# A change to a kernel

A Trainium2 kernel in raw Bass. Each change is traced through the code before it is run; then its result is given, and at the end why.

## The inputs

From the reference program:

~~~python
kernel_name = 'mk_adaln_d1_jaxref_r2_370ba4'
~~~

The reference program's inputs, by name, type and shape:

~~~text
L0_attn_x: float32 [8, 2048, 512]
L0_attn_time_decay: float32 [512]
L0_attn_time_first: float32 [512]
L0_attn_Wk: float32 [512, 512]
L0_attn_Wv: float32 [512, 512]
L0_attn_Wr: float32 [512, 512]
L0_attn_Wo: float32 [512, 512]
L0_attn_ln_gamma: float32 [512]
L0_attn_ln_beta: float32 [512]
L0_ffn_router_w0: float32 [512, 32]
L0_ffn_wg0: float32 [32, 512, 256]
L0_ffn_wu0: float32 [32, 512, 256]
L0_ffn_wd0: float32 [32, 256, 512]
L0_ffn_router_w1: float32 [512, 32]
L0_ffn_wg1: float32 [32, 512, 256]
L0_ffn_wu1: float32 [32, 512, 256]
L0_ffn_wd1: float32 [32, 256, 512]
L0_c: float32 [8, 512]
L0_wmod: float32 [512, 3072]
~~~

## The kernel

This version passes the check below. Parts that the changes do not touch are left out, as marked.

~~~python
from contextlib import ExitStack
import concourse.bass as bass
import concourse.mybir as mybir
P = 128
F32 = mybir.dt.float32
F32R = mybir.dt.float32r
BF16 = mybir.dt.bfloat16
U32 = mybir.dt.uint32
ALU = mybir.AluOpType
ACT = mybir.ActivationFunctionType
AX_X = mybir.AxisListType.X
EPS = 1e-5
TT = 512
TJ = TT // P
# ... lines 15 to 18 left out
OUTP, RANK, BACKT, LOGIT, FRONTT = 3, 7, 14, 19, 22
# ... lines 20 to 28 left out
    for sem, value in waits:
# ... lines 30 to 60 left out
def build(nc, x, vec, wkvr, wo, rw, wex, cT, wmod, out):
    B, T, C = x.shape
    N = B * T
    KC = C // P
    STEPS = N // TT
    SPB = T // TT
    G, E = 2, rw.shape[1] // 2
    GE = G * E
    H = 256
    WROW = KC * 2 * H + (H // P) * C
    ROWS = GE * N // P
    TILES = 2 * N // P + E
    SLOTS = G * TILES
    COLS = -(-SLOTS // P)
    assert SPB == 4 and KC == 4 and C == BANK and TILES % 8 == 0 and N % P == 0 and E == B * 4
# ... lines 76 to 78 left out
    h2g_d = nc.dram_tensor("h2g_d", (N + 2 * P, 2 * C), F32, kind="Internal").ap()
    list_d = nc.dram_tensor("list_d", ((ROWS + 1) * P, 2), F32, kind="Internal").ap()
    wsp_d = nc.dram_tensor("wsp_d", (GE * P, 2 * WROW), F32, kind="Internal").ap()
    with ExitStack() as whole:
        ident = whole.enter_context(nc.sbuf_tensor("ident", [P, P], F32))
# ... lines 84 to 89 stand in the diff
def stage_a(nc, L):
# ... lines 91 to 96 stand in the diff
    with ExitStack() as ctx:
        def sb(name, shape, dt=F32):
            return ctx.enter_context(nc.sbuf_tensor(name, shape, dt))
        def sem(name):
            return nc.alloc_semaphore(name)
        xin = sb("xin", [P, 4, TJ, C])
        hb = sb("hb", [P, TJ, C])
# ... lines 104 to 116 left out
        kv = sb("kv", [P, TT])
        wk = sb("wk", [P, TT])
        aa = sb("aa", [P, 2, TT])
        sTh = sb("sTh", [P, KC, TT], F32R)
        sTl = sb("sTl", [P, KC, TT], F32R)
# ... lines 122 to 129 stand in the diff
        i8 = sb("i8", [P, R, 8], U32)
        ixf = sb("ixf", [P, R, 2])
        nm = sb("nm", [P, R])
        d2 = sb("d2", [P, R])
        e2 = sb("e2", [P, R])
        den = sb("den", [P, R])
        hit = sb("hit", [P, 2, R, E])
        hits = sb("hits", [P, TJ, GE], BF16)
        qq = sb("qq", [P, TJ, GE])
        slf = sb("slf", [P, 2, R])
        mod = sb("mod", [P, 5, C])
        iota = sb("iota", [P, E])
# ... lines 142 to 149 left out
        half = sb("half", [P, TJ])
        stf, mvf, vaf, rsf = sb("stf", [P, TJ, 6]), sb("mvf", [P, TJ, 2]), sb("vaf", [P, TJ]), sb("rsf", [P, TJ])
        nmg = sb("nmg", [P, TJ])
        stg, mvg, vag, rsg = sb("stg", [P, TJ, 6]), sb("mvg", [P, TJ, 2]), sb("vag", [P, TJ]), sb("rsg", [P, TJ])
        stb, mvb, vab, rsb = sb("stb", [P, TJ, 6]), sb("mvb", [P, TJ, 2]), sb("vab", [P, TJ]), sb("rsb", [P, TJ])
        setup(nc, L, locals())
# ... lines 156 to 158 left out
        listed, zeroed = sem("listed"), sem("zeroed")
        stg_in = [sem(f"stg_in{i}") for i in range(4)]
        stg_out = [sem("stg_out0"), sem("stg_out1")]
        scattered = [sem("scattered0"), sem("scattered1")]
# ... lines 163 to 195 left out
        def bank(s, q):
            return ps[:, (s * GROUPS + q) % NBANK, :]
# ... lines 198 to 223 left out
        def _(sp):
# ... lines 225 to 243 left out
            def load_mod(b, first, n, sem_):
# ... lines 245 to 256 left out
            def stage_in(b, j):
# ... lines 258 to 261 left out
                if j in WO_PART:
                    k = WO_PART[j]
                    sp.dma_start(sraw[:, j % 4], L["wo"][k * P:(k + 1) * P, :]).then_inc(stg_in[j % 4], 16)
# ... lines 265 to 303 left out
            sp.dma_start(rows, pattern.unsqueeze(1).to_broadcast([P, ROWS // (8 * P), 8 * P * 2])).then_inc(listed, 16)
            sp.dma_start(list_d[ROWS * P:(ROWS + 1) * P, :].rearrange("n c -> (n c)").unsqueeze(0),
                         pattern[0:1, 0:2 * P]).then_inc(listed, 16)
# ... lines 307 to 332 left out
        def _(pe):
            def split3(o, lh, ll, rh, rl, first, last):
                nc.tensor.matmul(o, lh, rh, start=first, stop=False)
                nc.tensor.matmul(o, lh, rl, start=False, stop=False)
                return nc.tensor.matmul(o, ll, rh, start=False, stop=last)
            def project(b, s, dc, parts=(0, 1, 2)):
                d = slice(dc * P, (dc + 1) * P)
                for w in parts:
                    q = PROJ[dc][w]
                    bank_free(pe, b, s, q)
                    for k in range(KC):
                        if dc == 0 and w == 0:
                            pe.wait_ge(x_split, cnt(b, s, 4, k + 1))
                        last = split3(bank(s, q), wTh[:, w, k, d], wTl[:, w, k, d],
                                      xTh[:, k, :], xTl[:, k, :], k == 0, k == KC - 1)
                    last.then_inc(proj_done, 1)
            def back(b, s):
                pe.wait_ge(h2_ready, cnt(b, s - 1, 4, 4))
                for k in range(KC):
                    bank_free(pe, b, s, BACKT + k)
                    for j in range(TJ):
                        last = nc.tensor.transpose(bank(s, BACKT + k)[:, j * P:(j + 1) * P],
                                                   h2[:, j, k * P:(k + 1) * P], ident[:])
                    last.then_inc(backT_done, 1)
            def logits(b, s):
                bank_free(pe, b, s, LOGIT)
                pe.wait_ge(h2T_copied, cnt(b, s - 1, 4, 4))
                for j in range(TJ):
                    for k in range(KC):
                        last = nc.tensor.matmul(bank(s, LOGIT)[:, j * GE:(j + 1) * GE],
                                                h2T[:, k, j * P:(j + 1) * P], rws[:, k, :],
                                                start=(k == 0), stop=(k == KC - 1))
                last.then_inc(logit_done, 1)
            def front(b, s):
                pe.wait_ge(z_ready, cnt(b, s + 1, 4, 4))
                for k in range(KC):
                    bank_free(pe, b, s, FRONTT + k)
                    for j in range(TJ):
                        last = nc.tensor.transpose(bank(s, FRONTT + k)[:, j * P:(j + 1) * P],
                                                   hb[:, j, k * P:(k + 1) * P], ident[:])
                    last.then_inc(frontT_done, 1)
            def output(b, s):
# ... lines 375 to 377 left out
                for j in range(TJ):
                    t = slice(j * P, (j + 1) * P)
                    bank_free(pe, b, s, OUTP + j)
                    for k in range(KC):
                        last = split3(bank(s, OUTP + j), sTh[:, k, t], sTl[:, k, t],
                                      woh[:, k, :], wol[:, k, :], k == 0, k == KC - 1)
                    last.then_inc(out_done, 1)
            def ranks(b, s):
                bank_free(pe, b, s, RANK)
                pe.wait_ge(hits_ready, cnt(b, s - 2, 1, 1))
                o = bank(s, RANK)
                for j in range(TJ):
                    for i in range(j):
                        nc.tensor.matmul(o[:, j * GE:(j + 1) * GE], oneb[:], hits[:, i, :], start=(i == 0), stop=False)
                    nc.tensor.matmul(o[:, j * GE:(j + 1) * GE], tri[:], hits[:, j, :], start=(j == 0), stop=True)
                for j in range(TJ):
                    last = nc.tensor.matmul(o[:, TJ * GE:(TJ + 1) * GE], oneb[:], hits[:, j, :],
                                            start=(j == 0), stop=(j == TJ - 1))
                last.then_inc(rank_done, 1)
            def step(b, s, first):
                project(b, s, 0)
                if not (first and s == 0):
                    output(b, s)
                if not (first and s < 2):
                    ranks(b, s)
                project(b, s, 1)
                project(b, s, 2)
                if not (first and s == 0):
                    back(b, s)
                project(b, s, 3, (0,))
                if not (first and s == 0):
                    logits(b, s)
                project(b, s, 3, (1, 2))
                front(b, s)
            front(0, -1)
            for s in range(4):
                step(0, s, True)
# ... lines 415 to 422 stand in the diff
        @block.scalar
        def _(act):
            def chunk_k(b, s, dc):
                act.wait_ge(proj_done, cnt(b, s, 12, 3 * dc + 1))
# ... lines 427 to 448 left out
            def soften(b, s):
# ... lines 450 to 453 left out
                for r in range(R):
                    nc.scalar.activation(lgt[:, r, :], lgt[:, r, :], ACT.Exp, bias=nm[:, r:r + 1],
                                         accum_out=den[:, r:r + 1]).then_inc(exped, 1)
            def turned(b, s):
                for k in range(KC):
                    act.wait_ge(backT_done, cnt(b, s - 1, 4, k + 1))
                    wait(act, logit_done, cnt(b, s - 2, 1, 1))
                    if k == 0 and isinstance(b, int) and b == 0 and s == 1:
                        act.wait_ge(listed, 32)
                    nc.scalar.copy(h2T[:, k, :], bank(s, BACKT + k)).then_inc(h2T_copied, 1)
            def logits(b, s):
# ... lines 465 to 467 left out
                nc.scalar.copy(lgt[:].rearrange("p r e -> p (r e)"), bank(s, LOGIT)[:, 0:R * E]).then_inc(lg_copied, 1)
            def normed(b, s):
                act.wait_ge(g_nm, cnt(b, s + 1, 1, 1))
                for j in range(TJ):
# ... lines 472 to 478 left out
            def step(b, s, first):
                back_too = not (first and s == 0)
# ... lines 481 to 483 left out
                if not (first and s < 2):
# ... lines 485 to 520 left out
        def _(pool):
# ... lines 522 to 525 left out
            def receive(b, s, dc):
                pool.wait_ge(wkv_ready, cnt(b, s, 4, dc + 1))
                pool.wait_ge(r_sig, cnt(b, s, 4, dc + 1))
                nc.gpsimd.tensor_tensor(sg[:, dc % 2, :], sg[:, dc % 2, :], aa[:, dc % 2, :], ALU.mult
                                        ).then_inc(s_ready, 1)
            def scale_wo(b, j):
# ... lines 532 to 534 left out
                nc.gpsimd.tensor_tensor(sraw[:, j % 4], sraw[:, j % 4], mod[:, GA, :], ALU.mult).then_inc(wo_scaled, 1)
# ... lines 536 to 549 left out
            def scatter(b, s, first, last):
                if first == 0:
                    if isinstance(b, int) and b == 0 and s == 0:
                        pool.wait_ge(listed, 32)
                    gate(pool, (slot_ready, cnt(b, s, 1, 1)), (w_ready, cnt(b, s, 2, 2)), (id_ready, cnt(b, s, 1, 1)))
                for i in range(first, last):
                    nc.gpsimd.indirect_dma_start(
                        out=list_d, out_offset=bass.IndirectOffsetOnAxis(ap=sidx[:, s % 2, i:i + 1], axis=0),
                        in_=pairs[:, s % 2, i, :], in_offset=None).then_inc(scattered[s % 2], 16)
            def step(b, s, first):
                old = not (first and s < 2)
# ... lines 561 to 567 left out
                if not (first and s == 0):
                    rstd(b_var, vab, h2_ready, rsb, b_rstd, b, s - 1)
                if old:
                    scatter(b, s - 2, 0, 4)
                stage_lo(b, at + 2)
                receive(b, s, 1)
                if old:
                    scatter(b, s - 2, 4, 6)
                lo(b, s, 1)
                stage_lo(b, at + 3)
                if old:
                    scatter(b, s - 2, 6, 9)
                receive(b, s, 2)
                if old:
                    scatter(b, s - 2, 9, 11)
                stage_lo(b, at + 4)
                lo(b, s, 2)
                if old:
                    scatter(b, s - 2, 11, 16)
# ... lines 587 to 589 left out
                stage_lo(b, at + 6)
            rstd(f_var, vaf, h_ready, rsf, f_rstd, 0, 0)
            rstd(g_var, vag, z_ready, rsg, g_rstd, 0, 0)
            for s in range(4):
                step(0, s, True)
# ... lines 595 to 605 stand in the diff
            def norm_front(b, s, part):
                u = s % 4
                if part == 0:
                    dve.wait_ge(x_in[u], 16 * (b + s // 4 + 1) if isinstance(b, int) else b * 16 + (s // 4 + 1) * 16)
                    for j in range(TJ):
                        wait(dve, f_aggr, cnt(b, s - 1, 4, 4))
                        V.bn_stats(stf[:, j, :], xin[:, u, j, :]).then_inc(f_stats, 1)
                    for j in range(TJ):
# ... lines 614 to 618 left out
                    V.tensor_scalar(vaf[:], mvf[:, :, 1], EPS, None, ALU.add).then_inc(f_var, 1)
                elif part == 1:
# ... lines 621 to 624 left out
                    for j in range(TJ):
                        V.scalar_tensor_tensor(out=hb[:, j, :], in0=xin[:, u, j, :], scalar=mvf[:, j, 0:1],
                                               in1=mod[:, CA1, :], op0=ALU.subtract, op1=ALU.mult).then_inc(h_half, 1)
                elif part == 2:
                    dve.wait_ge(f_rstd, cnt(b, s, 1, 1))
                    for j in range(TJ):
                        dve.wait_ge(h_half, cnt(b, s, 4, j + 1))
                        V.scalar_tensor_tensor(out=hb[:, j, :], in0=hb[:, j, :], scalar=rsf[:, j:j + 1],
                                               in1=mod[:, SA, :], op0=ALU.mult, op1=ALU.add).then_inc(h_ready, 1)
                    for j in range(TJ):
# ... lines 635 to 637 left out
                    for j in range(TJ):
# ... lines 639 to 643 left out
                    V.tensor_scalar(vag[:], mvg[:, :, 1], EPS, None, ALU.add).then_inc(g_var, 1)
                else:
                    dve.wait_ge(g_rstd, cnt(b, s, 1, 1))
                    wait(dve, z_ready, cnt(b, s - 1, 4, 4))
                    V.scalar_tensor_tensor(out=nmg[:], in0=mvg[:, :, 0], scalar=-1.0, in1=rsg[:],
                                           op0=ALU.mult, op1=ALU.mult).then_inc(g_nm, 1)
# ... lines 650 to 654 left out
            def chunk(b, s, dc):
# ... lines 656 to 659 left out
                V.scalar_tensor_tensor(out=kv[:], in0=bank(s, PROJ[dc][1]), scalar=bias[:, 1, dc:dc + 1],
                                       in1=kb[:], op0=ALU.add, op1=ALU.mult).then_inc(kv_ready, 1)
# ... lines 662 to 669 left out
                V.scalar_tensor_tensor(out=wk[:], in0=kv[:], scalar=gs[:, dc, s:s + 1],
                                       in1=pw[:, dc, :], op0=ALU.mult, op1=ALU.mult).then_inc(wk_ready, 1)
                dve.wait_ge(wk_ready, cnt(b, s, 4, dc + 1))
                dve.wait_ge(carry, cnt(b, s, 4, dc + 1))
                V.tensor_tensor_scan(cs[:, 1:TT + 1], ones[:, 0:1].to_broadcast([P, TT]), wk[:],
                                     cs[:, 0:1], ALU.mult, ALU.add).then_inc(scan, 1)
# ... lines 676 to 678 left out
                V.scalar_tensor_tensor(out=aa[:, u, :], in0=kv[:], scalar=tfc[:, dc:dc + 1],
                                       in1=cs[:, 0:TT], op0=ALU.mult, op1=ALU.add).then_inc(wkv_ready, 1)
            def residual(b, s):
                u = s % 4
                for j in range(TJ):
                    dve.wait_ge(out_done, cnt(b, s, 4, j + 1))
                    V.tensor_tensor(xin[:, u, j, :], bank(s + 1, OUTP + j), xin[:, u, j, :],
                                    ALU.add).then_inc(x1_ready, 1)
# ... lines 687 to 689 left out
                for j in range(TJ):
# ... lines 691 to 695 left out
                V.tensor_scalar(vab[:], mvb[:, :, 1], EPS, None, ALU.add).then_inc(b_var, 1)
            def modulate(b, s):
# ... lines 698 to 701 left out
                for j in range(TJ):
                    V.scalar_tensor_tensor(out=h2[:, j, :], in0=xin[:, s % 4, j, :], scalar=mvb[:, j, 0:1],
                                           in1=mod[:, CB1, :], op0=ALU.subtract, op1=ALU.mult).then_inc(h2_half, 1)
                dve.wait_ge(b_rstd, cnt(b, s, 1, 1))
                for j in range(TJ):
                    dve.wait_ge(h2_half, cnt(b, s, 4, j + 1))
                    V.scalar_tensor_tensor(out=h2[:, j, :], in0=h2[:, j, :], scalar=rsb[:, j:j + 1],
                                           in1=mod[:, SB, :], op0=ALU.mult, op1=ALU.add).then_inc(h2_ready, 1)
            def topk(b, s):
                for r in range(R):
# ... lines 712 to 715 left out
                for r in range(R):
# ... lines 717 to 719 left out
                V.tensor_scalar(nm[:], m8[:, :, 0], -1.0, None, ALU.mult).then_inc(top_kept, 1)
# ... lines 721 to 728 left out
                V.tensor_tensor(hit[:], iota[:].unsqueeze(1).unsqueeze(1).to_broadcast([P, 2, R, E]),
                                ixf[:].rearrange("p r k -> p k r").unsqueeze(3).to_broadcast([P, 2, R, E]),
# ... lines 731 to 733 left out
                V.tensor_tensor(hits[:].rearrange("p j e -> p (j e)"), hit[:, 0].rearrange("p r e -> p (r e)"),
                                hit[:, 1].rearrange("p r e -> p (r e)"), ALU.add).then_inc(hits_ready, 1)
            def place(b, s):
                u = s % 2
                o = bank(s + 2, RANK)
                dve.wait_ge(rank_done, cnt(b, s, 1, 1))
                wait(dve, base_moved, cnt(b, s - 1, 1, 1))
                wait(dve, at_hit, cnt(b, s - 1, 1, 1))
                V.tensor_tensor(qq[:], o[:, 0:TJ * GE].rearrange("p (j e) -> p j e", j=TJ),
                                base[:].unsqueeze(1).to_broadcast([P, TJ, GE]), ALU.add).then_inc(rank_read, 1)
                dve.wait_ge(rank_read, cnt(b, s, 1, 1))
                V.tensor_tensor(base[:], o[:, TJ * GE:(TJ + 1) * GE], base[:], ALU.add).then_inc(base_moved, 1)
                dve.wait_ge(base_moved, cnt(b, s, 1, 1))
                V.tensor_tensor(hit[:].rearrange("p k r e -> p k (r e)"), hit[:].rearrange("p k r e -> p k (r e)"),
                                qq[:].rearrange("p j e -> p (j e)").unsqueeze(1).to_broadcast([P, 2, R * E]),
                                ALU.mult).then_inc(at_hit, 1)
                dve.wait_ge(at_hit, cnt(b, s, 1, 1))
                wait(dve, slot_ready, cnt(b, s - 1, 1, 1))
                V.tensor_reduce(slf[:], hit[:], AX_X, ALU.add).then_inc(at_sum, 1)
                dve.wait_ge(exped, cnt(b, s, 9, 9))
                wait(dve, scattered[u], dcnt(b, s - 2, 16))
                wv = pairs[:, u, :, 1].rearrange("p (r k) -> p r k", k=2)
                V.reciprocal(wv[:, :, 0], den[:]).then_inc(w_ready, 1)
                dve.wait_ge(w_ready, cnt(b, s, 2, 1))
                V.tensor_tensor(wv[:, :, 1], e2[:], wv[:, :, 0], ALU.mult).then_inc(w_ready, 1)
                V.tensor_scalar(pairs[:, u, :, 0], pairs[:, u, :, 0], 2.0 * TT, None, ALU.add).then_inc(id_ready, 1)
                dve.wait_ge(at_sum, cnt(b, s, 1, 1))
                V.tensor_copy(sidx[:, u, :].rearrange("p (r k) -> p k r", k=2), slf[:]).then_inc(slot_ready, 1)
            def step(b, s, first):
                norm_front(b, s + 1, 1)
                if not (first and s < 2):
# ... lines 765 to 767 left out
                if not (first and s == 0):
                    residual(b, s - 1)
                norm_front(b, s + 1, 3)
                if not (first and s < 2):
                    place(b, s - 2)
                if not (first and s == 0):
# ... lines 774 to 781 left out
            split_x(0, -1)
            norm_front(0, 1, 0)
            for s in range(4):
                step(0, s, True)
            with dve.Fori(1, B) as b:
# ... lines 787 to 794 stand in the diff
def setup(nc, L, A):
    B, KC, C, E, GE = L["B"], L["KC"], L["C"], L["E"], L["GE"]
    ps, ident = L["ps"], L["ident"]
    names = ("xin", "hb", "wTh", "wTl", "pw", "gs", "kb", "kv", "wk", "h2", "rws", "iota", "ones", "tri",
             "oneb", "bias", "tdc", "tfc", "gmc", "btc", "half", "hit", "h2T", "pairs", "mod", "aa", "sg")
    (xin, hb, wTh, wTl, pw, gs, kb, kv, wk, h2, rws, iota, ones, tri,
     oneb, bias, tdc, tfc, gmc, btc, half, hit, h2T, pairs, mod, aa, sg) = (A[n] for n in names)
# ... lines 802 to 809 left out
    with ExitStack() as ctx:
        def sem(name):
            return nc.alloc_semaphore(name)
# ... lines 813 to 820 left out
        block = ctx.enter_context(nc.Block())
        @block.sync
        def _(sp):
            for i, t in enumerate((tdc, tfc, gmc, btc)):
                sp.dma_start(t[:], L["vec"][i]).then_inc(small_in, 16)
            sp.dma_start(aa[:, 0, 0:KC * B], L["cT"]).then_inc(small_in, 16)
            for w in range(3):
                sp.dma_start(raw[w], L["wkvr"][w].rearrange("(k p) d -> p k d", p=P)).then_inc(raw_in[w], 16)
            for i in range(6):
                if i >= 3:
                    sp.wait_ge(modded, i - 2)
                sp.dma_start(wm[i % 3], L["wmod"][:, i * C:(i + 1) * C].rearrange("(k p) d -> p k d", p=P)
                             ).then_inc(wm_in[i % 3], 16)
            sp.dma_start(rws[:], L["rw"].rearrange("(k p) e -> p k e", p=P)).then_inc(rw_in, 16)
            for i, r in enumerate(ORDER):
                sp.wait_ge(row_done, i + 1)
                sp.dma_start(L["mod_d"][:, r * C:(r + 1) * C], mrow[i]).then_inc(mod_out, 16)
# ... lines 838 to 840 left out
        def _(pool):
            g = nc.gpsimd
            g.memset(ident[:], 0.0).then_inc(filled, 1)
# ... lines 844 to 850 left out
            g.iota(pattern[:, :, :, 0], [[0, 8], [1, P]], base=L["N"], channel_multiplier=0,
                   allow_small_or_imprecise_dtypes=True)
            ids = pairs[:].rearrange("p u (j k) c -> p u j k c", j=TJ)[:, :, :, :, 0]
            for u in range(2):
                g.iota(ids[:, u], [[P, TJ], [0, 4]], base=(u - 2) * TT, channel_multiplier=1,
# ... lines 856 to 861 stand in the diff
                            pattern=[[-1, P]], channel_multiplier=1)
            g.affine_select(out=tri[:], in_=tri[:], compare_op=ALU.is_gt, fill=0.0, base=0,
                            pattern=[[1, P]], channel_multiplier=-1)
        @block.scalar
        def _(act):
# ... lines 867 to 874 left out
        def _(pe):
            for w in range(3):
# ... lines 877 to 879 left out
                for dc in range(KC):
                    for k in range(KC):
                        at = w * KC + dc
                        last = nc.tensor.matmul(ps[:, 6, at:at + 1], raw[w][:, k, dc * P:(dc + 1) * P],
                                                btc[:, k:k + 1], start=(k == 0), stop=(k == KC - 1))
                last.then_inc(biased, 1)
            pe.wait_ge(silu, 1)
            for i in range(6):
                pe.wait_ge(wm_in[i % 3], 16 * (i // 3 + 1))
                for k in range(KC):
                    last = nc.tensor.matmul(ps[0:B, i, :], csil[:, k, :], wm[i % 3][:, k, :],
                                            start=(k == 0), stop=(k == KC - 1))
                last.then_inc(modded, 1)
        @block.vector
        def _(dve):
            V = nc.vector
            n = [0]
            def link(ins):
                n[0] += 1
                ins.then_inc(chain, 1)
                dve.wait_ge(chain, n[0])
            dve.wait_ge(sig, 3)
            V.tensor_tensor(csil, cin, csig, ALU.mult).then_inc(silu, 1)
            for w in range(3):
                dve.wait_ge(raw_in[w], 16)
                dve.wait_ge(biased, w + 1)
                for k in range(KC):
                    V.tensor_scalar(raw[w][:, k, :], raw[w][:, k, :], gmc[:, k:k + 1], None,
                                    ALU.mult).then_inc(scaled, 1)
            V.tensor_copy(bias[:].rearrange("p w k -> p (w k)"), ps[:, 6, 0:3 * KC])
# ... lines 910 to 914 left out
            link(V.tensor_copy(tdn, tdc[:]))
            m = 1
            while m < TT:
                V.tensor_tensor(pw[:, :, m:2 * m], pw[:, :, 0:m], tdn.unsqueeze(2).to_broadcast([P, KC, m]),
                                ALU.mult).then_inc(chain, 1)
                n[0] += 1
                dve.wait_ge(chain, n[0])
                link(V.tensor_tensor(tdn, tdn, tdn, ALU.mult))
                m *= 2
            for i in range(3):
                link(V.tensor_tensor(gs[:, :, i + 1:i + 2], gs[:, :, i:i + 1], tdn.unsqueeze(2), ALU.mult))
            for i, r in enumerate(ORDER):
                dve.wait_ge(modded, i + 1)
                p = ps[0:B, i, :]
                if r in (SA, SB):
                    V.tensor_copy(mrow[i], p).then_inc(row_done, 1)
                elif r in (CA1, CB1):
                    V.tensor_scalar(mrow[i], p, 1.0, None, ALU.add).then_inc(row_done, 1)
                else:
                    sign, size = kv[0:B, :], wk[0:B, :]
                    link(V.tensor_scalar(size, p, -1.0, None, ALU.mult))
                    link(V.tensor_tensor(size, size, p, ALU.max))
                    link(V.tensor_scalar(size, size, 0.25, 0.5 if r == GBH else 1.0, ALU.max, ALU.mult))
                    link(V.tensor_scalar(sign, p, 0.0, 2.0, ALU.is_ge, ALU.mult))
                    V.scalar_tensor_tensor(out=mrow[i], in0=sign, scalar=-1.0, in1=size, op0=ALU.add,
                                           op1=ALU.mult).then_inc(row_done, 1)
                    dve.wait_ge(row_done, i + 1)
def stage_c(nc, L):
# ... lines 943 to 948 stand in the diff
    W = 4
    RING = 8
    NIT = SLOTS // 8
    PER = TILES // W
    with ExitStack() as ctx:
        def sb(name, shape, dt=F32):
            return ctx.enter_context(nc.sbuf_tensor(f"c_{name}", shape, dt))
        def sem(name):
            return ctx.enter_context(nc.semaphore(f"c_{name}"))
        cntu = sb("cntu", [P, GE], U32)
        tiles = sb("tiles", [P, GE])
# ... lines 960 to 966 stand in the diff
        lane = sb("lane", [P, COLS], U32)
        deep = sb("deep", [P, COLS])
        place = sb("place", [P, COLS])
        past = sb("past", [P, COLS, GE])
        ended = sb("ended", [P, COLS, GE])
        eidx = sb("eidx", [P, COLS])
# ... lines 973 to 976 left out
        rowu = sb("rowu", [P, COLS], U32)
        lists = sb("lists", [P, COLS, P, 2])
        idx = sb("idx", [P, COLS * P], U32)
        ws = sb("ws", [P, COLS * P])
        eord = sb("eord", [1, COLS * P], U32)
        cand = sb("cand", [P, COLS, P])
        tmax = sb("tmax", [P, COLS])
        before = sb("before", [1, COLS * P])
        odd = sb("odd", [P, COLS * P])
        must = sb("must", [1, COLS * P], U32)
# ... lines 987 to 992 left out
        hTh = sb("hTh", [P, 2, HC, P], F32R)
        hTl = sb("hTl", [P, 2, HC, P], F32R)
        yo = sb("yo", [P, 4, C])
        wc = sb("wc", [P, 4])
# ... lines 997 to 1002 stand in the diff
        xT_done, gu_done, hT_done, y_done = sem("xT_done"), sem("gu_done"), sem("hT_done"), sem("y_done")
        x_hi, x_lo, silu, h_ready, h_hi, h_lo = (sem(n) for n in ("x_hi", "x_lo", "silu", "h_ready", "h_hi", "h_lo"))
        wc_ready, y_ready, added = sem("wc_ready"), sem("y_ready"), [sem("added0"), sem("added1")]
        t_max, t_must = sem("t_max"), sem("t_must")
# ... lines 1007 to 1014 left out
        block = ctx.enter_context(nc.Block())
        @block.sync
        def _(sp):
            def expert(n):
                return sp.value_load(eord[0:1, bass.ds(n, 1)], min_val=0, max_val=GE - 1)
            def weights(it, s):
# ... lines 1021 to 1024 left out
                if isinstance(n, int) and n < W:
                    for sem_, _, a, z in loads:
                        sp.dma_start(wt[:, u, a:z].bitcast(F32), wsp_d[bass.ds(e * P, P), a:z]).then_inc(sem_, 16)
                    return
                for sem_, used, a, z in loads:
                    gate(sp, (used, cp(it, s - W)))
                    old = expert(n - W)
                    with sp.If_ne(sp.to_reg(e), sp.to_reg(old)):
                        sp.dma_start(wt[:, u, a:z].bitcast(F32), wsp_d[bass.ds(e * P, P), a:z]).then_inc(sem_, 16)
# ... lines 1034 to 1038 left out
            sp.wait_ge(t_exp, 1)
# ... lines 1040 to 1047 left out
                sp.wait_ge(w_gu[u], 16 * (SLOTS // W))
                sp.wait_ge(w_d[u], 16 * (SLOTS // W))
        @block.gpsimd
        def _(pool):
            def gather(n):
# ... lines 1053 to 1069 stand in the diff
            pool.wait_ge(t_must, 1)
            for n in range(SLOTS):
                pool.wait_ge(y_ready, n + 1)
                if n + RING < SLOTS:
                    gather(n + RING)
# ... lines 1075 to 1082 left out
                nc.gpsimd.indirect_dma_start(
                    out=out, out_offset=bass.IndirectOffsetOnAxis(ap=idx[:, n:n + 1], axis=0),
                    in_=yo[:, n % 4, :], in_offset=None, compute_op=ALU.add).then_inc(added[n % 2], 16)
# ... lines 1086 to 1088 left out
        def _(pe):
            def split3(o, lh, ll, rh, rl, first, last):
                nc.tensor.matmul(o, lh, rh, start=first, stop=False)
                nc.tensor.matmul(o, lh, rl, start=False, stop=False)
                return nc.tensor.matmul(o, ll, rh, start=False, stop=last)
            def turn_x(it, s):
# ... lines 1095 to 1097 left out
                for k in range(KC):
                    last = nc.tensor.transpose(ps[:, 4 + s % 2, k * P:(k + 1) * P],
                                               xg[:, r, k * P:(k + 1) * P], ident[:])
                last.then_inc(xT_done, 1)
            def gate_up(it, s):
# ... lines 1103 to 1106 left out
                for k in range(KC):
                    hi, lo = (wt[:, u, a + k * 2 * H:a + (k + 1) * 2 * H] for a in (0, GU // 2))
                    last = split3(ps[:, v, :], xh[:, v, k, :], xl[:, v, k, :], hi, lo, k == 0, k == KC - 1)
                last.then_inc(gu_done, 1)
            def turn_h(it, s):
# ... lines 1112 to 1114 left out
                for q in range(HC):
                    last = nc.tensor.transpose(ps[:, 2 + v, q * P:(q + 1) * P], hh[:, v, q * P:(q + 1) * P], ident[:])
                last.then_inc(hT_done, 1)
            def down(it, s):
# ... lines 1119 to 1121 left out
                wait(pe, y_ready, cp(it, s - 2))
                for q in range(HC):
                    hi, lo = (wt[:, u, a + q * C:a + (q + 1) * C] for a in (GU, GU + HC * C))
                    last = split3(ps[:, 6 + v, :], hTh[:, v, q, :], hTl[:, v, q, :], hi, lo, q == 0, q == HC - 1)
                last.then_inc(y_done, 1)
# ... lines 1127 to 1154 stand in the diff
            with pe.Fori(1, NIT - 1) as it:
                turn(it)
            turn(NIT - 1, final=True)
            down(NIT - 1, 7)
        @block.scalar
        def _(act):
            def swish(it, s):
                act.wait_ge(gu_done, cp(it, s))
                wait(act, h_ready, cp(it, s - 2))
                nc.scalar.activation(sil[:, s % 2, :], ps[:, s % 2, 0:H], ACT.Silu).then_inc(silu, 1)
            def xhi(it, s):
                act.wait_ge(xT_done, cp(it, s))
                wait(act, gu_done, cp(it, s - 2))
                nc.scalar.copy(xh[:, s % 2].rearrange("p k t -> p (k t)"), ps[:, 4 + s % 2, :]).then_inc(x_hi, 1)
            def hhi(it, s):
                act.wait_ge(hT_done, cp(it, s))
                wait(act, y_done, cp(it, s - 2))
                nc.scalar.copy(hTh[:, s % 2].rearrange("p q t -> p (q t)"), ps[:, 2 + s % 2, 0:H]).then_inc(h_hi, 1)
            def weight(it, s):
                wait(act, y_ready, cp(it, s - 4))
                nc.scalar.copy(wc[:, s % 4:s % 4 + 1], ws[:, bass.ds(it * 8 + s, 1)]).then_inc(wc_ready, 1)
            def split_in(it, k):
                rows = bass.ds(it * P, P)
# ... lines 1178 to 1182 left out
            def split_out(it, k):
                rows = bass.ds(it * P + E * P, P)
# ... lines 1185 to 1187 left out
            def turn(it, splitting=False, first=False, final=False):
                for s in range(8):
# ... lines 1190 to 1194 left out
                    if splitting:
# ... lines 1196 to 1199 left out
                        if s == 2 and not first:
# ... lines 1201 to 1208 left out
            turn(0, splitting=True, first=True)
            with act.Fori(1, E - 1) as it:
                turn(it, splitting=True)
            turn(E - 1, splitting=True)
            with act.Fori(E, NIT - 1) as it:
                turn(it)
            turn(NIT - 1, final=True)
        @block.vector
# ... lines 1217 to 1222 stand in the diff
                dve.wait_ge(chain, n[0])
            def find_lists():
                V.memset(ones[:], 1.0)
                link(V.tensor_tensor(tiles[:], base[:], first_entry[:], ALU.subtract))
                link(V.tensor_scalar(tiles[:], tiles[:], P - 1.0, None, ALU.add))
                link(V.tensor_copy(cntu[:], tiles[:]))
                link(V.tensor_scalar(cntu[:], cntu[:], 7, None, ALU.logical_shift_right))
                for g in range(G):
                    last = V.memset(start[:, g:g + 1], 1.0 * g * TILES)
                link(last)
                link(V.tensor_copy(tiles[:], cntu[:]))
# ... lines 1234 to 1240 stand in the diff
                link(V.tensor_tensor(loc[:], slot[:], sg288[:], ALU.subtract))
                V.tensor_scalar(lane[:], loc[:], W - 1, None, ALU.bitwise_and)
                link(V.tensor_scalar(loc[:], loc[:], 2, None, ALU.logical_shift_right))
                link(V.tensor_copy(deep[:], loc[:]))
                link(V.tensor_tensor(deep[:], deep[:], sg288[:], ALU.add))
                link(V.scalar_tensor_tensor(out=place[:], in0=lane[:], scalar=1.0 * PER, in1=deep[:],
                                            op0=ALU.mult, op1=ALU.add))
                cumb = cum[:].unsqueeze(1).to_broadcast([P, COLS, GE])
                link(V.tensor_tensor(past[:], cumb, place[:].unsqueeze(2).to_broadcast([P, COLS, GE]), ALU.is_le))
                V.tensor_reduce(eidx[:], past[:], AX_X, ALU.add)
                link(V.tensor_tensor(ended[:], past[:], cumb, ALU.mult))
                link(V.tensor_reduce(began[:], ended[:], AX_X, ALU.max))
                V.tensor_tensor(over[:], eidx[:], lim[:], ALU.is_gt)
                link(V.tensor_tensor(began[:], began[:], sg288[:], ALU.max))
                link(V.tensor_tensor(began[:], place[:], began[:], ALU.subtract))
                link(V.scalar_tensor_tensor(out=row[:], in0=eidx[:], scalar=1.0 * (N // P), in1=began[:],
                                            op0=ALU.mult, op1=ALU.add))
                link(V.scalar_tensor_tensor(out=row[:], in0=over[:], scalar=2.0 * ROWS, in1=row[:],
                                            op0=ALU.mult, op1=ALU.add))
# ... lines 1260 to 1293 stand in the diff
                v = s % 2
                dve.wait_ge(silu, cp(it, s))
                wait(dve, hT_done, cp(it, s - 2))
                V.tensor_tensor(hh[:, v, :], ps[:, v, H:2 * H], sil[:, v, :], ALU.mult).then_inc(h_ready, 1)
            def xlo(it, s):
                dve.wait_ge(x_hi, cp(it, s))
                V.tensor_tensor(xl[:, s % 2].rearrange("p k t -> p (k t)"), ps[:, 4 + s % 2, :],
                                xh[:, s % 2].rearrange("p k t -> p (k t)").bitcast(F32), ALU.subtract).then_inc(x_lo, 1)
            def hlo(it, s):
                dve.wait_ge(h_hi, cp(it, s))
                V.tensor_tensor(hTl[:, s % 2].rearrange("p q t -> p (q t)"), ps[:, 2 + s % 2, 0:H],
                                hTh[:, s % 2].rearrange("p q t -> p (q t)").bitcast(F32), ALU.subtract).then_inc(h_lo, 1)
            def weigh(it, s):
# ... lines 1307 to 1309 left out
                V.scalar_tensor_tensor(out=yo[:, s % 4, :], in0=ps[:, 6 + s % 2, :], scalar=wc[:, s % 4:s % 4 + 1],
                                       in1=xg[:, s % RING, C:2 * C], op0=ALU.mult, op1=ALU.mult).then_inc(y_ready, 1)
# ... lines 1312 to 1314 left out
            def turn(it, first=False, splitting=False, final=False):
                for s in range(8):
                    hidden(it, s)
                    if not (first and s == 0):
                        weigh(it, s - 1) if s else weigh(it - 1, 7)
                    if not (final and s >= 6):
                        xlo(it, s + 2)
                    hlo(it, s)
                    if splitting and s in (0, 3, 6):
                        stage_lo(it, s // 3)
            find_lists()
# ... lines 1326 to 1331 stand in the diff
            with dve.Fori(E, NIT - 1) as it:
                turn(it)
            turn(NIT - 1, final=True)
            weigh(NIT - 1, 7)
def kernel(**inputs):
# ... lines 1337 to 1341 left out
    E, C, H = a["L0_ffn_wg0"].shape
    KC, HC = C // P, H // P
    def experts(i):
        wg, wu = (a[f"L0_ffn_{n}{i}"].reshape(E, KC, P, H) for n in ("wg", "wu"))
        gu = np.stack([wg, wu], axis=3).transpose(0, 2, 1, 3, 4).reshape(E * P, KC * 2 * H)
        wd = a[f"L0_ffn_wd{i}"].reshape(E, HC, P, C).transpose(0, 2, 1, 3).reshape(E * P, HC * C)
        return np.concatenate([gu, wd], axis=1)
    arrays = {
# ... lines 1350 to 1354 left out
        "rw": np.concatenate([a["L0_ffn_router_w0"], a["L0_ffn_router_w1"]], axis=1),
# ... lines 1356 to 1362 left out
    t = {n: nc.dram_tensor(n, v.shape, mybir.dt.from_np(v.dtype), kind="ExternalInput").ap()
         for n, v in arrays.items()}
    out = nc.dram_tensor("out", (x.shape[0] * x.shape[1] + 2 * P, C), mybir.dt.from_np(x.dtype), kind="ExternalOutput").ap()
# ... lines 1366 to 1368 left out
    return r.results[0]["out"][:x.shape[0] * x.shape[1]].reshape(x.shape)
~~~

## The check

Each version is built for the chip and then run in the instruction-level simulator with its race detector on. The run must end, and the outputs must be finite and agree with the reference within bounds. A version can fail by a data race, a semaphore race, a deadlock, NaN or inf, wrong values, a read of memory that it has not written, or a refusal by the build. The simulator fills memory that was never written with NaN and refuses most reads of bytes that still belong to an earlier tile.

## Change 1, to the kernel above

~~~diff
--- before.py
+++ after.py
@@ -84,6 +84,9 @@
         ps = whole.enter_context(nc.psum_tensor("ps", [P, NBANK, BANK], F32))
         base = whole.enter_context(nc.sbuf_tensor("base", [P, GE], F32))
         first_entry = whole.enter_context(nc.sbuf_tensor("first_entry", [P, GE], F32))
+        slot = whole.enter_context(nc.sbuf_tensor("slot", [P, COLS], U32))
+        sidx = whole.enter_context(nc.sbuf_tensor("sidx", [P, 2, TJ * G * 2], U32))
+        pairs = whole.enter_context(nc.sbuf_tensor("pairs", [P, 2, TJ * G * 2, 2], F32))
         with nc.cleanup_on_exit():
             stage_a(nc, locals())
         stage_c(nc, locals())
@@ -91,6 +94,7 @@
     B, KC, GE, E, G, C = L["B"], L["KC"], L["GE"], L["E"], L["G"], L["C"]
     N, wex, out = L["N"], L["wex"], L["out"]
     ps, ident, base, first_entry = L["ps"], L["ident"], L["base"], L["first_entry"]
+    sidx, pairs = L["sidx"], L["pairs"]
     xf, mod_d, h2g_d, list_d, wsp_d = L["xf"], L["mod_d"], L["h2g_d"], L["list_d"], L["wsp_d"]
     ROWS = L["ROWS"]
     R = TJ * G
@@ -122,8 +126,6 @@
         h2 = sb("h2", [P, TJ, C])
         sraw = sb("sraw", [P, 4, C])
         shigh = sb("shigh", [P, 2, C], F32R)
-        sidx = sb("sidx", [P, 2, R * 2], U32)
-        pairs = sb("pairs", [P, 2, R * 2, 2])
         rws = sb("rws", [P, KC, GE])
         lgt = sb("lgt", [P, R, E])
         m8 = sb("m8", [P, R, 8])
@@ -415,8 +417,8 @@
             with pe.Fori(1, B) as b:
                 for s in range(4):
                     step(b, s, False)
+            ranks(B, 0)
             output(B, 0)
-            ranks(B, 0)
             back(B, 0)
             logits(B, 0)
             ranks(B, 1)
@@ -595,11 +597,11 @@
             with pool.Fori(1, B) as b:
                 for s in range(4):
                     step(b, s, False)
+            scatter(B, -2, 0, 3)
             rstd(b_var, vab, h2_ready, rsb, b_rstd, B, -1)
-            scatter(B, -2, 0, 16)
-            scatter(B, -1, 0, 16)
+            scatter(B, -2, 3, 16)
             pool.wait_ge(scattered[0], 2 * B * 16 * 16)
-            pool.wait_ge(scattered[1], 2 * B * 16 * 16)
+            pool.wait_ge(scattered[1], (2 * B - 1) * 16 * 16)
         @block.vector
         def _(dve):
             V = nc.vector
@@ -787,8 +789,8 @@
                 for s in range(4):
                     step(b, s, False)
             topk(B, -2)
+            place(B, -2)
             residual(B, -1)
-            place(B, -2)
             modulate(B, -1)
             topk(B, -1)
             place(B, -1)
@@ -856,6 +858,7 @@
                        allow_small_or_imprecise_dtypes=True)
             for t in (L["base"], L["first_entry"]):
                 g.iota(t[:], [[L["N"], GE]], base=0, channel_multiplier=0, allow_small_or_imprecise_dtypes=True)
+            g.iota(L["slot"][:], [[P, L["COLS"]]], base=0, channel_multiplier=1)
             g.iota(iota[:], [[1, E]], base=0, channel_multiplier=0, allow_small_or_imprecise_dtypes=True)
             pool.wait_ge(filled, 2)
             g.affine_select(out=ident[:], in_=ident[:], compare_op=ALU.not_equal, fill=1.0, base=0,
@@ -943,6 +946,7 @@
     KC, C, H, N, E, GE, G, B = L["KC"], L["C"], L["H"], L["N"], L["E"], L["GE"], L["G"], L["B"]
     ROWS, TILES, SLOTS, COLS = L["ROWS"], L["TILES"], L["SLOTS"], L["COLS"]
     ps, ident, base, first_entry = L["ps"], L["ident"], L["base"], L["first_entry"]
+    slot, sidx, pairs = L["slot"], L["sidx"], L["pairs"]
     h2g_d, list_d, wsp_d, wex, out = L["h2g_d"], L["list_d"], L["wsp_d"], L["wex"][1], L["out"]
     HC = H // P
     GU = 2 * KC * 2 * H
@@ -960,7 +964,6 @@
         cum = sb("cum", [P, GE])
         start = sb("start", [P, G])
         ones = sb("ones", [P, 1])
-        slot = sb("slot", [P, COLS], U32)
         sgrp = sb("sgrp", [P, COLS])
         sg288 = sb("sg288", [P, COLS])
         loc = sb("loc", [P, COLS], U32)
@@ -997,6 +1000,7 @@
         stg = sb("stg", [P, 3, 1024])
         sgh = sb("sgh", [P, 3, 1024], F32R)
         numbered, chain, listed, l_in = sem("numbered"), sem("chain"), sem("listed"), sem("l_in")
+        placed, t_read = sem("placed"), sem("t_read")
         t_done, t_idx, t_ws, t_exp = sem("t_done"), sem("t_idx"), sem("t_ws"), sem("t_exp")
         w_gu, w_d = ([sem(f"{n}{u}") for u in range(W)] for n in ("w_gu", "w_d"))
         x_in = [sem(f"x_in{r}") for r in range(RING)]
@@ -1053,17 +1057,19 @@
                 nc.gpsimd.indirect_dma_start(
                     out=xg[:, n % RING, :], out_offset=None, in_=h2g_d,
                     in_offset=bass.IndirectOffsetOnAxis(ap=idx[:, n:n + 1], axis=0)).then_inc(x_in[n % RING], 16)
-            nc.gpsimd.iota(slot[:], [[P, COLS]], base=0, channel_multiplier=1).then_inc(numbered, 1)
-            nc.gpsimd.iota(before[:], [[16, COLS * P // 2], [0, 2]], base=0, channel_multiplier=0,
-                           allow_small_or_imprecise_dtypes=True).then_inc(numbered, 1)
-            nc.gpsimd.iota(odd[:], [[0, COLS * P // 2], [P, 2]], base=0, channel_multiplier=0,
-                           allow_small_or_imprecise_dtypes=True).then_inc(numbered, 1)
+            for i in range(sidx.shape[2]):
+                nc.gpsimd.indirect_dma_start(
+                    out=list_d, out_offset=bass.IndirectOffsetOnAxis(ap=sidx[:, 1, i:i + 1], axis=0),
+                    in_=pairs[:, 1, i, :], in_offset=None).then_inc(placed, 16)
             list_rows = list_d.rearrange("(r n) c -> r (n c)", n=P)
             pool.wait_ge(listed, 1)
+            pool.wait_ge(placed, 16 * sidx.shape[2])
             for c in range(COLS):
                 nc.gpsimd.indirect_dma_start(
                     out=lists[:, c].rearrange("p n c -> p (n c)"), out_offset=None, in_=list_rows,
                     in_offset=bass.IndirectOffsetOnAxis(ap=rowu[:, c:c + 1], axis=0)).then_inc(l_in, 16)
+            nc.gpsimd.iota(before[:], [[16, COLS * P // 2], [0, 2]], base=0, channel_multiplier=0,
+                           allow_small_or_imprecise_dtypes=True).then_inc(numbered, 1)
             pool.wait_ge(t_idx, 1)
             for n in range(RING):
                 gather(n)
@@ -1127,28 +1133,30 @@
             def turn(it, first=False, final=False):
                 for s in range(8):
                     gate_up(it, s)
+                    if first and s == 0:
+                        pe.wait_ge(t_read, 1)
                     if not (first and s == 0):
                         down(it, s - 1) if s else down(it - 1, 7)
                     if not (final and s >= 6):
                         turn_x(it, s + 2)
                     turn_h(it, s)
+            pe.wait_ge(listed, 1)
+            for c in range(COLS):
+                last = nc.tensor.transpose(ps[0:1, 4 + c // 4, c % 4 * P:(c % 4 + 1) * P], eidx[:, c:c + 1], ident[:])
+            last.then_inc(t_done, 1)
             pe.wait_ge(l_in, 16 * COLS)
             for k in range(2):
                 for c in range(COLS):
                     last = nc.tensor.transpose(ps[:, 2 * k + c // 4, c % 4 * P:(c % 4 + 1) * P], lists[:, c, :, k], ident[:])
                 last.then_inc(t_done, 1)
             for c in range(COLS):
-                last = nc.tensor.transpose(ps[0:1, 4 + c // 4, c % 4 * P:(c % 4 + 1) * P], eidx[:, c:c + 1], ident[:])
-            last.then_inc(t_done, 1)
-            for c in range(COLS):
                 nc.tensor.transpose(ps[0:1, 6 + c // 4, c % 4 * P:(c % 4 + 1) * P], lists[:, c, 0, 0:1], ident[:])
             pe.wait_ge(t_max, 1)
             for c in range(COLS):
-                o = ps[0:1, 5, (1 + c) * P:(2 + c) * P] if c < 3 else ps[0:1, 7, (c - 2) * P:(c - 1) * P]
+                o = ps[0:1, 7, (1 + c) * P:(2 + c) * P] if c < 3 else ps[0:1, 1, (c - 1) * P:c * P]
                 last = nc.tensor.transpose(o, tmax[:, c:c + 1], ident[:])
             last.then_inc(t_done, 1)
             pe.wait_ge(t_exp, 1)
-            pe.wait_ge(t_must, 1)
             turn_x(0, 0)
             turn_x(0, 1)
             turn(0, first=True)
@@ -1217,6 +1225,12 @@
         def _(dve):
             V = nc.vector
             n = [0]
+            emin = cand[0:1].rearrange("p c n -> p (c n)")
+            emax = odd[0:1]
+            meet = lists[0:1].rearrange("p c n k -> p (c n k)").rearrange("p (a n) -> p a n", a=2)
+            n1 = COLS * P - 1
+            def flat(k):
+                return ps[:, 2 * k:2 * k + 2, :].rearrange("p a b -> p (a b)")[:, 0:COLS * P]
             def link(ins):
                 n[0] += 1
                 ins.then_inc(chain, 1)
@@ -1234,7 +1248,6 @@
                 for g in range(G):
                     last = V.tensor_tensor_scan(cum[:, g * E:(g + 1) * E], ones[:, 0:1].to_broadcast([P, E]),
                                                 tiles[:, g * E:(g + 1) * E], start[:, g:g + 1], ALU.mult, ALU.add)
-                dve.wait_ge(numbered, 1)
                 link(V.tensor_scalar(sgrp[:], slot[:], 1.0 * TILES, None, ALU.is_ge))
                 link(V.tensor_scalar(sg288[:], sgrp[:], 1.0 * TILES, None, ALU.mult))
                 V.tensor_scalar(lim[:], sgrp[:], 1.0 * E, E - 1.0, ALU.mult, ALU.add)
@@ -1260,34 +1273,34 @@
                 link(V.tensor_scalar(row[:], row[:], 1.0 * ROWS, None, ALU.min))
                 V.tensor_tensor(eidx[:], eidx[:], lim[:], ALU.min)
                 V.tensor_copy(rowu[:], row[:]).then_inc(listed, 1)
+                pair = odd[:].rearrange("p (n two) -> p n two", two=2)
+                V.memset(pair[:, :, 0:1], 0.0)
+                link(V.memset(pair[:, :, 1:2], 1.0 * P))
+                dve.wait_ge(t_done, 1)
+                V.tensor_copy(eord[:], flat(2)[0:1, :]).then_inc(t_exp, 1)
             def keep_lists():
-                def flat(k):
-                    return ps[:, 2 * k:2 * k + 2, :].rearrange("p a b -> p (a b)")[:, 0:COLS * P]
+                dve.wait_ge(t_done, 2)
+                link(V.scalar_tensor_tensor(out=odd[:], in0=flat(0), scalar=1.0 * N, in1=odd[:],
+                                            op0=ALU.is_ge, op1=ALU.mult))
+                V.tensor_tensor(idx[:], flat(0), odd[:], ALU.add).then_inc(t_idx, 1)
                 dve.wait_ge(l_in, 16 * COLS)
                 link(V.scalar_tensor_tensor(out=cand[:], in0=lists[:, :, :, 0], scalar=1.0 * N, in1=lists[:, :, :, 0],
                                             op0=ALU.is_lt, op1=ALU.mult))
                 V.tensor_reduce(tmax[:], cand[:], AX_X, ALU.max).then_inc(t_max, 1)
-                dve.wait_ge(t_done, 1)
-                dve.wait_ge(numbered, 3)
-                link(V.scalar_tensor_tensor(out=odd[:], in0=flat(0), scalar=1.0 * N, in1=odd[:],
-                                            op0=ALU.is_ge, op1=ALU.mult))
-                V.tensor_tensor(idx[:], flat(0), odd[:], ALU.add).then_inc(t_idx, 1)
-                dve.wait_ge(t_done, 2)
+                dve.wait_ge(t_done, 3)
                 V.tensor_copy(ws[:], flat(1)).then_inc(t_ws, 1)
-                emin = cand[0:1].rearrange("p c n -> p (c n)")
-                emax = odd[0:1]
-                meet = lists[0:1].rearrange("p c n k -> p (c n k)").rearrange("p (a n) -> p a n", a=2)
                 dve.wait_ge(t_idx, 1)
                 dve.wait_ge(t_done, 4)
-                V.tensor_copy(eord[:], flat(2)[0:1, :]).then_inc(t_exp, 1)
+                dve.wait_ge(t_max, 1)
                 V.tensor_copy(emin, ps[0:1, 6:8, :].rearrange("p a b -> p (a b)")[:, 0:COLS * P])
-                V.tensor_copy(emax[:, 0:3 * P], ps[0:1, 5, P:4 * P])
-                link(V.tensor_copy(emax[:, 3 * P:COLS * P], ps[0:1, 7, P:(COLS - 2) * P]))
-                n1 = COLS * P - 1
-                V.tensor_tensor(meet[:, 0, 0:n1], emin[:, 1:], emax[:, 0:n1], ALU.is_le)
+                V.tensor_copy(emax[:, 0:3 * P], ps[0:1, 7, P:4 * P])
+                link(V.tensor_copy(emax[:, 3 * P:COLS * P], ps[0:1, 1, 2 * P:(COLS - 1) * P]))
+                V.tensor_tensor(meet[:, 0, 0:n1], emin[:, 1:], emax[:, 0:n1], ALU.is_le).then_inc(t_read, 1)
+            def keep_order():
                 link(V.tensor_tensor(meet[:, 1, 0:n1], emin[:, 0:n1], emax[:, 1:], ALU.is_le))
+                dve.wait_ge(t_read, 1)
                 link(V.tensor_tensor(meet[:, 0, 0:n1], meet[:, 0, 0:n1], meet[:, 1, 0:n1], ALU.mult))
-                dve.wait_ge(numbered, 2)
+                dve.wait_ge(numbered, 1)
                 V.scalar_tensor_tensor(out=must[:, 0:n1], in0=meet[:, 0, 0:n1], scalar=16.0, in1=before[:, 0:n1],
                                        op0=ALU.mult, op1=ALU.add).then_inc(t_must, 1)
             def hidden(it, s):
@@ -1326,6 +1339,7 @@
             keep_lists()
             xlo(0, 0)
             xlo(0, 1)
+            keep_order()
             turn(0, first=True, splitting=True)
             with dve.Fori(1, E) as it:
                 turn(it, splitting=True)
~~~

### Trace

1. The hunks in order.
- build: `slot`, `sidx` and `pairs` are allocated in `whole`.
- stage_a: takes `sidx` and `pairs` from L; its own allocations go.
- PE tail: `ranks(B, 0)` moves before `output(B, 0)`.
- Pool tail: three scatters of step -2 go before `rstd`, 13 after; the 16 of step -1 leave; `scattered[1]` target drops.
- DVE tail: `place(B, -2)` moves before `residual`.
- setup: iota of `slot` added.
- stage_c: names, semaphores `placed` and `t_read`; Pool issues 16 scatters from `sidx[:, 1]`; iotas of `slot` and `odd` go, `before` moves.
- stage_c PE: `eidx` transposes first; `tmax` output in banks 7 and 1; the `t_must` wait gives way to `t_read`.
- stage_c DVE: `odd` by memset, `eord` early, `keep_lists` split with `keep_order` after two `xlo`.

2. Shapes. `sg288` matches TILES = 288, so B = 8, E = 32, GE = 64, N = 16384, SLOTS = 576, COLS = 5, COLS*P = 640. R = TJ*G = 8, so `TJ * G * 2` = 16 = R*2. The moved tensors keep shape and dtype.

3. Does stage_c still fit? Its printed tensors can be summed, taking the left-out ones from their use. `wt` 4*24576 = 98304 and `xg` 32768 give 131072. `lists` 5120 and seven of 2560 give 154112. `past` and `ended` give 156672. `xh`, `xl` 8192; `sil`, `hh` 4096; `hTh`, `hTl` 4096; `yo` 8192: 181248. `stg`, `sgh` 24576: 205824. `ident`, `base`, `first_entry` and `cntu`, `tiles`, `cum` 1792: 207616. Small ones are about 300, and `sidx` 128 plus `pairs` 256 bring about 208300. The Trainium skill's SBUF page leaves about 208 KiB. Rounding of some twenty small tensors stays below the remaining 4.5 KB or so.

4. Who writes `slot`, `pairs` and `sidx` before stage_c reads? Setup's Pool writes `slot`; the numbers p + 128c are those of the removed iota. `place(B, -1)` writes `pairs[:, 1]` and `sidx[:, 1]`, since -1 % 2 = 1. Its last increments are no longer waited by Pool. The ordering rests on leaving stage_a's block: setup's `affine_select` of `tri` has no increment and PE reads `tri` in the next block, so block exit must order engine work. On that basis both hand-overs hold.

5. Semaphore totals at Pool's tail. Odd steps number 2B = 16, each 16 DMAs of 16. The last odd step has left, so 15*256 = 3840 = `(2 * B - 1) * 16 * 16`. Even steps all stay: 4096. `scatter(B, -2, 0, 3)` has first == 0 and takes the gate; the remaining part follows it on the same engine.

6. Can the reordered tails wait in a circle? DVE does topk(-2), place(-2), residual(-1). `place` waits `rank_done`, which PE's `ranks(B, 0)` gives after `hits_ready` from topk(-2). RANK's bank follows group FRONTT+3 of the preceding step, if GROUPS is 26; that is read in ordinary loop steps, not by residual. `place` waits `exped`, and ACT's tail is left out; previously `place(B, -2)` already preceded modulate, so soften could not depend on modulate. `scattered[0]` for step -4 was issued in the loop's s = 2 trip. Pool then scatters three, waits `b_var` from residual, and continues; modulate waits `b_rstd`, which comes. No printed cycle.

7. The moved scatters in stage_c. All 16 increment `placed`, and `pool.wait_ge(placed, 16 * sidx.shape[2])` needs 256, the complete total. The Trainium skill's DMA page says only the full increments show landed data. The gathers of `list_d` follow that wait, so they read complete rows. Earlier scatters were waited in stage_a.

8. PE's early transposes. `pe.wait_ge(listed, 1)` waits for the `rowu` copy, after the final `eidx` min on DVE; DVE is FIFO. Output: bank 4 columns 0-511, bank 5 columns 0-127. `t_done` runs 1 (`eidx`), 2 (lists k = 0), 3 (k = 1), 4 (`tmax`). DVE reads `flat(2)` after 1, `flat(0)` after 2, `flat(1)` after 3, and the rest after 4. Each number matches.

9. Does bank 1 collide? `flat(0)` covers bank 0 and bank 1 columns 0-127. `tmax` for c = 3, 4 goes to bank 1 columns 256-383 and 384-511. PE waits `t_max` first. The DVE order is `odd`, `idx` (both reading bank 1), linked `cand`, then the reduce that gives `t_max`. Both bank reads are therefore over. For c = 0..2 the output is bank 7 columns 128-511, beside column 0-127 written by PE itself. DVE's `ws` read of banks 2 and 3 may overlap, but in different banks.

10. Reading back: `emax[:, 0:384]` from bank 7 [128:512]; `emax[:, 384:640]` from bank 1 [256:512], 256 each. `emin` takes bank 6 and bank 7 [0:128]. The values are placed as before.

11. What replaces `t_must` on PE? `t_exp` follows the read of banks 4 and 5, so `turn_x(0, 0)` and `(0, 1)` are free there. `gate_up(0, 0)` writes bank 0 before `t_read`; bank 0's readers ended before `t_max`, which PE has passed. Next comes `pe.wait_ge(t_read, 1)`, after the linked copies from banks 6, 7 and 1. Then `down(0, 0)` in bank 6 and `gate_up(0, 1)` in bank 1 follow safely; `turn_h(0, 0)` writes bank 2, read by `ws` earlier.

12. SBUF aliases. `emin` overwrites `cand[0:1]`: the added `t_max` wait covers the reduce. `emax` overwrites `odd[0:1]`: `t_idx` covers its reader. `meet` overwrites `lists[0:1]`: `t_done` 4 covers PE's transposes, `t_max` DVE's reads. `odd` itself is now 0, 128 alternating by two memsets, the second linked; the same values as `[P, 2]` with step 128.

13. Is there a loop through `keep_order`? `xlo(0, 0)` needs `x_hi`, ACT, `turn_x`, `x_in`, and Pool's eight gathers after `t_idx`. Pool waits `t_must` only after those gathers. `keep_order` needs `numbered` 1, from the `before` iota issued ahead of the `t_idx` wait. In it `meet[:, 1]` is linked and `t_read` waited before the product. Left-out ACT waits are not tested here; none printed adds a dependency on `t_must`.

14. Forecast. No fault stands in the printed lines. The riskiest new access is the `tmax` transposes into bank 1, where DVE has been reading; PE's `pe.wait_ge(t_max, 1)` closes it, and `t_read` closes its later reuse. The remaining doubt lies in the left-out ACT tail and bank bookkeeping. A pass is expected.

Verdict before the run: it passes the check (chance of passing: 82 in 100).

### Result

The version passed the check. It also gave the right result on a Trainium2 chip.

## Why change 1 passed

A near version failed with a data race:

~~~text
RaceCondition: Single-core race (core 0)
READ(c_odd) without proper synchronization with prior op WRITE(c_odd) which is DVE instruction #3487, but this READ is only synchronized with DVE instructions through #3486.
Prior Instruction I-22300 : DVE Memset out=[dt.float32@c_odd_set:[[640, 128], [2, 320]]] mode=Const constant=0 
[cut]
~~~

From that version to this one:

~~~diff
--- before.py
+++ after.py
@@ -1276,5 +1276,5 @@
                 pair = odd[:].rearrange("p (n two) -> p n two", two=2)
                 V.memset(pair[:, :, 0:1], 0.0)
-                V.memset(pair[:, :, 1:2], 1.0 * P)
+                link(V.memset(pair[:, :, 1:2], 1.0 * P))
                 dve.wait_ge(t_done, 1)
                 V.tensor_copy(eord[:], flat(2)[0:1, :]).then_inc(t_exp, 1)
@@ -1299,4 +1299,5 @@
             def keep_order():
                 link(V.tensor_tensor(meet[:, 1, 0:n1], emin[:, 0:n1], emax[:, 1:], ALU.is_le))
+                dve.wait_ge(t_read, 1)
                 link(V.tensor_tensor(meet[:, 0, 0:n1], meet[:, 0, 0:n1], meet[:, 1, 0:n1], ALU.mult))
                 dve.wait_ge(numbered, 1)
~~~

The change removes Pool's iota into `odd` and the old `dve.wait_ge(numbered, 3)` that protected its read. Vector now fills `odd` with two memsets and reads it later in `keep_lists`, as `in1=odd[:]`. Both accesses are on one engine, and `link(V.memset(pair[:, :, 1:2], 1.0 * P))` orders them: `link` increments `chain` and makes Vector wait for that count. The VectorE queue is strict FIFO by the skill page on PSUM, so a wait on the second memset also covers the first.

The near version lacks that `link`; it also lacks the `dve.wait_ge(t_read, 1)` in `keep_order`, which orders `meet`, a view of `lists`, and not the memsets of `odd` that the message names. Its message names a READ of `c_odd` against the memset with `constant=0`, instruction #3487, and says the read is synchronised only through #3486. The reader is likely that `scalar_tensor_tensor`. #3486 is likely the `rowu` copy, whose `listed` increment reaches Vector through PE's `t_done`. The memsets come after it, so `t_done` does not cover them.

The rule comes from the message: program order on Vector alone does not order a write and a read. The skill page on VectorE agrees that its drain does not make a same-engine read-after-write safe, though it measured that one intervening Vector op removed the staleness; the near version's chip effect is not run.

The trace in hindsight. The deciding point lies in step 12, "by two memsets, the second linked", but there it serves only the values; the trace never says that the `link` replaces `numbered` 3 or that the `odd` read needs it. It ranked the `tmax` write into bank 1 as riskiest, and that closes through `t_max` as step 9 shows. The recount agrees: 3840 for `scattered[1]`, 256 for `placed`, columns 256 to 511 of bank 1, and about 208300 of about 212,800 bytes. Step 3 sized left-out tensors from their use, step 4 inferred block-exit ordering, and steps 6 and 13 rested on left-out ACT waits and an assumed GROUPS. The pass settles that the space sufficed and that this run neither hung nor raced there.

To carry over. When a buffer's fill moves from another engine onto the engine that reads it, and the old cross-engine wait goes, check that a semaphore wait or an explicit drain still covers the last new write before the read; a wait that stems from an earlier instruction on that engine does not.
